# A change to a kernel

A Trainium2 kernel in raw Bass. Each change is traced through the code before it is run; then its result is given, and at the end why.

## The inputs

From the reference program:

~~~python
kernel_name = 'mk_decoder_preln_d4_seqx_r8_aa96a4'
~~~

The reference program's inputs, by name, type and shape:

~~~text
x: float32 [32, 64, 128]
ctx_1024: float32 [32, 64, 128]
L0_attn_Wq: float32 [128, 128]
L0_attn_bq: float32 [128]
L0_attn_Wk: float32 [128, 128]
L0_attn_bk: float32 [128]
L0_attn_Wv: float32 [128, 128]
L0_attn_bv: float32 [128]
L0_attn_rel_bias: float32 [31, 16]
L0_attn_Wo: float32 [128, 128]
L0_attn_bo: float32 [128]
L0_xattn_wqg: float32 [128]
L0_xattn_bqg: float32 [128]
L0_xattn_wkg: float32 [128]
L0_xattn_bkg: float32 [128]
L0_xattn_wvg: float32 [128]
L0_xattn_bvg: float32 [128]
L0_xattn_wql: float32 [128]
L0_xattn_bql: float32 [128]
L0_xattn_wkl: float32 [128]
L0_xattn_bkl: float32 [128]
L0_xattn_wvl: float32 [128]
L0_xattn_bvl: float32 [128]
L0_xattn_wp: float32 [128]
L0_xattn_bp: float32 [128]
L0_ffn_Wr: float32 [128, 8]
L0_ffn_W1: float32 [8, 128, 512]
L0_ffn_b1: float32 [8, 512]
L0_ffn_W2: float32 [8, 512, 128]
L0_ffn_b2: float32 [8, 128]
L1_attn_W_qkv: float32 [128, 3072]
L1_attn_W_o1: float32 [1024, 128]
L1_attn_W_o2: float32 [128, 128]
L1_attn_gamma: float32 [128]
L1_xattn_W_q: float32 [128, 128]
L1_xattn_W_k: float32 [128, 128]
L1_xattn_W_v: float32 [128, 128]
L1_xattn_W_o: float32 [128, 128]
L1_ffn_gate_weight: float32 [8, 128]
L1_ffn_ln_gamma: float32 [128]
L1_ffn_ln_beta: float32 [128]
L1_ffn_wi: float32 [8, 128, 512]
L1_ffn_wo: float32 [8, 512, 128]
L1_ffn_conf_w1: float32 [64, 128]
L1_ffn_conf_b1: float32 [64]
L1_ffn_conf_w2: float32 [1, 64]
L1_ffn_conf_b2: float32 [1]
L1_ffn_comp_w: float32 [1, 128]
L1_ffn_comp_b: float32 [1]
L2_attn_W_DQ: float32 [64, 8]
L2_attn_W_UQ: float32 [8, 64]
L2_attn_W_DKV: float32 [128, 8]
L2_attn_W_UKV: float32 [16, 128]
L2_attn_W_QR: float32 [64, 8]
L2_attn_W_KR: float32 [64, 8]
L2_attn_W_O: float32 [8, 8]
L2_attn_q_norm_w: float32 [8]
L2_attn_k_norm_w: float32 [8]
L2_xattn_igate_kernel: float32 [384, 4]
L2_xattn_igate_bias: float32 [4]
L2_xattn_fgate_kernel: float32 [384, 4]
L2_xattn_fgate_bias: float32 [4]
L2_xattn_outnorm_scale: float32 [128]
L2_ffn_rms_weight: float32 [128]
L2_ffn_gate_w: float32 [8, 128]
L2_ffn_w1: float32 [8, 448, 128]
L2_ffn_w2: float32 [8, 128, 448]
L2_ffn_w3: float32 [8, 448, 128]
L3_attn_Wq: float32 [128, 128]
L3_attn_Wk: float32 [128, 128]
L3_attn_Wv: float32 [128, 128]
L3_attn_Wo: float32 [128, 128]
L3_attn_bo: float32 [128]
L3_attn_rel_emb: float32 [17]
L3_xattn_Wq: float32 [128, 128]
L3_xattn_bq: float32 [128]
L3_xattn_Wk: float32 [128, 128]
L3_xattn_bk: float32 [128]
L3_xattn_Wv: float32 [128, 128]
L3_xattn_bv: float32 [128]
L3_xattn_Wo: float32 [128, 128]
L3_xattn_bo: float32 [128]
L3_ffn_n1_w: float32 [128]
L3_ffn_qkv_w: float32 [384, 128]
L3_ffn_o_w: float32 [128, 128]
L3_ffn_n2_w: float32 [128]
L3_ffn_gate_w: float32 [8, 128]
L3_ffn_up_w: float32 [512, 128]
L3_ffn_down_w: float32 [128, 512]
~~~

## The kernel

This version passes the check below. Parts that the changes do not touch are left out, as marked.

~~~python
from collections import namedtuple
from contextlib import ExitStack
import numpy as np
import concourse.bass as bass
from concourse import mybir
F32 = mybir.dt.float32
ALU = mybir.AluOpType
ACT = mybir.ActivationFunctionType
AX = mybir.AxisListType
P = 128
D = 128
B, S = 32, 64
# ... lines 13 to 20 left out
HEADS, HD = 16, 8
# ... lines 22 to 33 left out
def shape_constants():
# ... lines 35 to 39 left out
    out["head_of_row"] = (p[:, None] % 64 // HD == np.arange(HEADS // 2)[None]) * 1.0
    out["causal"] = np.where(k[None, :] <= q[:, None], 0.0, -BIG)
# ... lines 42 to 47 left out
    out["ones"] = np.ones((P, P))
# ... lines 49 to 61 left out
def pair_columns(w):
    return w.reshape(w.shape[0], HEADS // 2, 2, HD).transpose(0, 2, 1, 3).reshape(w.shape[0], D)
# ... lines 64 to 75 left out
def lay_out(i):
# ... lines 77 to 80 left out
    def attention(name, wq, wk, wv, wo):
        small[name + "_wq"], small[name + "_wk"] = wq, wk
        small[name + "_wv"], small[name + "_wo"] = pair_columns(wv), wo
# ... lines 84 to 105 left out
    tile16 = lambda w: np.tile(w, (1, HEADS))
# ... lines 107 to 111 left out
    for h in range(HEADS):
        wo[h * HD:(h + 1) * HD, h * HD:(h + 1) * HD] = i[a + "O"].T
    small["L2a_wo"] = wo
    small["L2a_qn"] = column(np.tile(i["L2_attn_q_norm_w"], HEADS))
    small["L2a_kn"] = row(np.tile(i["L2_attn_k_norm_w"], HEADS))
# ... lines 117 to 139 left out
    turned = w[:, :2 * INNER].reshape(D, 2 * HEADS, 2, 32)[:, :, ::-1].reshape(D, 2 * INNER)
    v = w[:, 2 * INNER:].reshape(D, HEADS // 4, 2, 2, WH).transpose(0, 2, 1, 3, 4).reshape(D, INNER)
# ... lines 142 to 164 left out
class Core:
    def __init__(self, nc, ctx, where, big):
# ... lines 167 to 183 left out
        self.oT = self.buf("oT", [P, GROUP])
# ... lines 185 to 189 left out
        self.row_max = self.buf("row_max", [P, NT, HEADS])
        self.row_inv = self.buf("row_inv", [P, NT, HEADS])
        self.bias0 = self.buf("bias0", [P, HEADS * S])
        self.decay3 = self.buf("decay3", [P, S])
        self.vx = self.buf("vx", [P, 2 * HT, 2, HEADS // 2, 2 * (HD + 1)])
        self.minus_half = self.buf("minus_half", [P, 2 * HEADS])
# ... lines 196 to 202 left out
        self.arena = self.buf("arena", [P, ROOMS * HEADS * S])
        self.ps = ctx.enter_context(nc.psum_tensor("ps", [P, 8, 512], F32))
# ... lines 205 to 211 left out
    def w(self, name):
        at, n, rows = self.where[name]
        return self.small[0:rows, at:at + n]
# ... lines 215 to 221 left out
class SomeTiles(Core):
    def __init__(self, c, first, end):
        own, columns = slice(first, end), slice(first * P, end * P)
        self.nt, self.own_tiles = end - first, own
        self.nc, self.where, self.small, self.big, self.ps = c.nc, c.where, c.small, c.big, c.ps
        self.halves, self.turns, self.loaded = c.halves, c.turns, c.loaded
        self.context, self.arena, self.ring = c.context, c.arena, c.ring
        self.bias0, self.decay3, self.minus_half = c.bias0, c.decay3, c.minus_half
# ... lines 230 to 233 left out
        self.hT, self.ctxT, self.oT = c.hT[:, columns], c.ctxT[:, columns], c.oT[:, columns]
# ... lines 235 to 238 left out
def bcast(ap, dim, n):
    ap = ap.unsqueeze(dim)
    shape = list(ap.shape)
    shape[dim] = n
    return ap.to_broadcast(shape)
def tok(t):
    return slice(t * P, (t + 1) * P)
# ... lines 246 to 259 left out
        var = rstd
    g.tensor_scalar(c.var_eps[:, own], var, eps, None, ALU.add).then_inc(s.var_eps, 1)
    g.wait_ge(s.var_eps, q + 1)
    g.tensor_tensor(rstd, c.var_eps[:, own], c.minus_half[:, 0:HT], ALU.pow).then_inc(s.rstd, 1)
UNIT_NORM = "stats moments var_eps rstd normed"
def unit_norm(c, k):
    places = c.norm_places[k]
    names = ["stats_of", "moments_of", "var_eps_of", "rstd_of"] + UNIT_NORM.split()
    return namedtuple("UnitNorm", names)(*places, *signals(c, UNIT_NORM))
def measure(v, m, src, u, n=1):
    for t in range(u * n, u * n + n):
        v.bn_stats(m.stats_of[:, t], src[:, t]).then_inc(m.stats, 1)
    for t in range(u * n, u * n + n):
        v.wait_ge(m.stats, t + 1)
        v.bn_aggr(m.moments_of[:, t], m.stats_of[:, t]).then_inc(m.moments, 1)
def invert(c, g, m, u, n=1):
    own = slice(u * n, u * n + n)
    g.wait_ge(m.moments, u * n + n)
    g.tensor_scalar(m.var_eps_of[:, own], m.moments_of[:, own, 1], 1e-5, None, ALU.add).then_inc(m.var_eps, 1)
    g.wait_ge(m.var_eps, u + 1)
    g.tensor_tensor(m.rstd_of[:, own], m.var_eps_of[:, own], c.minus_half[:, 0:n], ALU.pow).then_inc(m.rstd, 1)
def scale(v, m, src, dst, u, n=1):
    v.wait_ge(m.rstd, u + 1)
    for t in range(u * n, u * n + n):
        v.tensor_scalar(dst[:, t], src[:, t], m.moments_of[:, t, 0:1], m.rstd_of[:, t:t + 1],
                        ALU.subtract, ALU.mult).then_inc(m.normed, 1)
TURN = "turned_ps turned "
def turn_tensor(c, pe, ready, s, src, half=0, bank_free=None):
    for t in range(4 * half, 4 * half + 4):
        if ready is not None:
            pe.wait_ge(ready, t + 1)
        if half > 0:
            pe.wait_ge(bank_free, t - 3)
        pe.transpose(c.ps[:, t % 4, 0:P], src[:, t], c.w("ident")).then_inc(s.turned_ps, 1)
def turn_scalar(c, act, s, dst, half=0):
    for t in range(4 * half, 4 * half + 4):
        act.wait_ge(s.turned_ps, t + 1)
        act.copy(dst[:, tok(t)], c.ps[:, t % 4, 0:P]).then_inc(s.turned, 1)
def quarter(q):
    return slice(q * HT * P, (q + 1) * HT * P)
def tiles_of(q):
    return range(q * HT, (q + 1) * HT)
def norm_measure(c, v, s, src, q):
    for t in tiles_of(q):
        v.bn_stats(c.stats[:, t], src[:, t]).then_inc(s.stats, 1)
    for t in tiles_of(q):
        v.wait_ge(s.stats, t + 1)
        v.bn_aggr(c.moments[:, t], c.stats[:, t]).then_inc(s.moments, 1)
def norm_scale(c, v, s, src, dst, q, kind="mean", weight=None, shift=None):
    v.wait_ge(s.rstd, q + 1)
    for t in tiles_of(q):
        if kind == "rms":
            v.scalar_tensor_tensor(out=dst[:, t], in0=src[:, t], scalar=c.rstd[:, t:t + 1], in1=weight,
                                   op0=ALU.mult, op1=ALU.mult).then_inc(s.ready, 1)
        else:
            v.tensor_scalar(dst[:, t], src[:, t], c.moments[:, t, 0:1], c.rstd[:, t:t + 1],
                            ALU.subtract, ALU.mult).then_inc(s.scaled, 1)
    if kind == "rms":
        return
    own = slice(q * HT, (q + 1) * HT)
    v.wait_ge(s.scaled, HT * (q + 1))
    v.tensor_tensor(dst[:, own], dst[:, own], bcast(weight, 1, HT), ALU.mult).then_inc(s.weighted, 1)
    v.wait_ge(s.weighted, q + 1)
    v.tensor_tensor(dst[:, own], dst[:, own], bcast(shift, 1, HT), ALU.add).then_inc(s.ready, HT)
def store(c, out_dram):
    nc = c.nc
    c.turn_over()
    s = signals(c, "out")
    with nc.Block() as block:
        @block.sync
        def _(sp):
            sp.dma_start(out_dram, c.x[:]).then_inc(s.out, 16)
            sp.wait_ge(s.out, 16)
        @block.gpsimd
        def _(g):
            c.begin(g)
def attention(c, n, keys_from="h", mode="plain", q_scale=1.0, exp_scale=1.0, bias=False,
              out_bias=False, rms=False, loads=None):
    nc, nt = c.nc, c.nt
    quarters = nt // HT
# ... lines 340 to 346 stand in the diff
        following = unit_norm(c, 1)
    latent, sparse = mode == "latent", mode == "sparse"
    if latent:
        l = signals(c, "maps_ps copied squared sums means root step q_normed k_normed k_weighted k_added")
    if sparse:
        sp = signals(c, "row_starts top less_max summed candidates tau compared row_open open_ps count_open step "
                     "shifted_tau less_tau")
    kvT = c.hT if keys_from == "h" else c.ctxT
    src = c.hn if rms else c.h
    queries = lambda q: c.q[:, (q % 2) * 512:(q % 2 + 1) * 512]
    keys = lambda q: c.room(2)[:, (q % 2) * 512:(q % 2 + 1) * 512]
    in_ring = lambda t: slice(t % 8 * P, (t % 8 + 1) * P)
    kx = lambda t: c.room(t % 2)
    if sparse:
        places = [c.room(k) for k in (3, 4, 5, 8, 9, 10)]
        places += [c.ring[:].rearrange("p s n -> p (s n)")[:, k * 1024:(k + 1) * 1024] for k in range(2)]
        buf = lambda t: places[t]
    else:
        buf = lambda t: c.room(3 + t % 3)
    probsT = lambda t: c.room(6 + t % 2)
    of_tiles = lambda q, k: c.tiny[:, HT * q:HT * q + HT, 4 * k:4 * k + 4].rearrange("p t a b -> p t (a b)")
    sums, rms_of = (lambda t: of_tiles(t // HT, 0)[:, t % HT]), (lambda t: of_tiles(t // HT, 1)[:, t % HT])
    maps = lambda t: c.room(8, 2)[:, (t % 4) * 384:(t % 4 + 1) * 384]
    squares = lambda t: c.room(10)[:, (t % 4) * 256:(t % 4 + 1) * 256]
    scores_ps = c.ps[:, 0:2].rearrange("p m n -> p (m n)")
    maps_ps = lambda t: c.ps[:, 6 + t % 2, 0:384]
    values_ps = lambda t, u, b: c.ps[part(u), 6 + t % 2, 384 + b * 64:448 + b * 64] if latent else \
        c.ps[part(u), 7, t % HT * P + b * 64:t % HT * P + b * 64 + 64]
    o_ps = lambda t: c.ps[:, 4 + t % 2, 0:144]
# ... lines 376 to 382 stand in the diff
        if loads:
            @block.sync
            def _(sp):
                for e in range(SLOTS):
                    c.load_expert(sp, loads, e)
        @block.tensor
        def _(pe):
            def turn(q):
                if rms:
                    pe.wait_ge(r.ready, HT * (q + 1))
                if q > 0:
                    pe.wait_ge(s.q_ready, HT * q)
                for t in tiles_of(q):
                    last = pe.transpose(c.ps[:, 6, tok(t % HT)], src[:, t], c.w("ident"))
                last.then_inc(s.turned_ps, 1)
            def keys_and_queries(q):
                pe.wait_ge(s.turned, q + 1)
                if q > 0:
                    pe.wait_ge(s.vx_ready, values_taken(q))
                pe.matmul(c.ps[:, 7], c.w(n + "_wk"), kvT[:, quarter(q)], start=True, stop=True).then_inc(s.k_ps, 1)
                pe.matmul(c.ps[:, 6], c.w(n + "_wq"), c.hT[:, quarter(q)], start=True, stop=True).then_inc(s.q_ps, 1)
            def values_of(t):
                wv = c.v_of_h[:] if latent else c.w(n + "_wv")
                for b in range(2):
                    for u in range(2):
                        last = pe.matmul(values_ps(t, u, b), kvT[:, seq(t, b)], wv[:, part(u)], start=True, stop=True)
                return last
            def values(q):
                pe.wait_ge(s.keys_ready, HT * (q + 1))
                for t in tiles_of(q):
                    last = values_of(t)
                last.then_inc(s.v_ps, 1)
            def latent_maps(t):
                pe.wait_ge(s.turned, t // HT + 1)
                if t >= 2:
                    pe.wait_ge(s.vx_ready, 2 * (t - 1))
                    pe.wait_ge(l.copied, t - 1)
                if t % HT == 1 and t > 1:
                    pe.wait_ge(s.keys_ready, t - 1)
                pe.matmul(maps_ps(t), c.hT[:, tok(t)], c.q_of_h[:], start=True, stop=True)
                values_of(t).then_inc(l.maps_ps, 1)
            def latent_turn(q):
                pe.wait_ge(l.copied, HT * (q + 1))
                pe.wait_ge(s.vx_ready, values_taken(q + 1))
                pe.wait_ge(l.q_normed, HT * (q + 1))
                for t in tiles_of(q):
                    last = pe.transpose(c.ps[:, 6, tok(t % HT)], c.att[:, t], c.w("ident"))
                last.then_inc(s.q_ps, 1)
                pe.wait_ge(l.k_added, HT * (q + 1))
                for t in tiles_of(q):
                    last = pe.transpose(c.ps[:, 7, tok(t % HT)], c.hn[:, t], c.w("ident"))
                last.then_inc(s.k_ps, 1)
            def scores(t):
                pe.wait_ge(s.q_ready, t + 1)
                pe.wait_ge(s.kx_ready, t + 1)
                if t > 0:
                    pe.wait_ge(scores_read, t)
                for m in range(2):
                    for b in range(2):
                        at = t % 8 * P + b * S
                        last = pe.matmul(c.ps[part(b), m], c.q[part(m), at:at + S],
                                         kx(t)[part(m), b * 512:(b + 1) * 512], start=True, stop=True)
                last.then_inc(s.scores_ps, 1)
            def turn_probs(t):
                pe.wait_ge(s.probs_ready, t + 1)
                for k in range(2):
                    if t >= 1:
                        pe.wait_ge(s.probsT_ready, 2 * (t - 1) + k + 1)
                    for j in range(4):
                        last = pe.transpose(c.ps[:, 2 + k, j * P:(j + 1) * P],
                                            buf(t)[:, (4 * k + j) * P:(4 * k + j + 1) * P], c.w("ident"))
                    last.then_inc(s.probsT_ps, 1)
            def weigh_values(t):
                if t >= 2:
                    pe.wait_ge(s.y_added, t - 1)
                pe.wait_ge(s.vx_ready, 2 * (t + 1) if latent else 2 * (t // HT + 1))
                pe.wait_ge(s.probsT_ready, 2 * t + 2)
                for j in range(HEADS // 2):
                    for b in range(2):
                        last = pe.matmul(o_ps(t)[part(b), j * 18:(j + 1) * 18],
                                         probsT(t)[:, seq(j, b)], c.vx[:, t % 8, b, j], start=True, stop=True)
                last.then_inc(s.o_ps, 1)
            def turn_output(t):
                pe.wait_ge(s.att_ready, t + 1)
# ... lines 467 to 473 stand in the diff
                for t in tiles_of(0):
                    latent_maps(t)
                latent_turn(0)
            else:
                keys_and_queries(0)
            if sparse:
                for t in range(nt):
                    scores(t)
                    if t == 0:
                        values(0)
                        turn(1)
                        keys_and_queries(1)
                        values(1)
                pe.wait_ge(sp.row_open, 1)
                pe.matmul(c.ps[0:1, 3, 0:1], c.row_open[:], c.w("ones")[:, 0:1], start=True, stop=True)\
                    .then_inc(sp.open_ps, 1)
            for k in range(nt + lag + 2):
                ahead, step = k // HT + 1, k % HT
                if not sparse:
                    if k < nt:
                        scores(k)
                    if k == 0 and not latent:
                        values(0)
                    if ahead < quarters and step == 0:
                        turn(ahead)
                if 0 <= k - lag < nt:
                    turn_probs(k - lag)
                if 0 <= k - lag - 2 < nt:
                    turn_output(k - lag - 2)
                if 0 <= k - lag - 1 < nt:
                    weigh_values(k - lag - 1)
                if 0 <= k - lag - 2 < nt:
                    project(k - lag - 2)
                if ahead < quarters and not sparse:
                    if latent and step < 2:
                        for t in range(HT * ahead + 2 * step, HT * ahead + 2 * step + 2):
                            latent_maps(t)
                    if latent and step == 3:
                        latent_turn(ahead)
                    if not latent and step == 1:
                        keys_and_queries(ahead)
                    if not latent and step == 2:
                        values(ahead)
        @block.scalar
        def _(act):
            def take_turned(q):
                act.wait_ge(s.turned_ps, q + 1)
                act.copy(c.hT[:, quarter(q)], c.ps[:, 6]).then_inc(s.turned, 1)
            def take_keys(q):
                act.wait_ge(s.k_ps, q + 1)
                if q >= 2:
                    act.wait_ge(s.kx_ready, HT * (q - 1))
                if bias:
                    act.activation(keys(q), c.ps[:, 7], ACT.Identity, bias=c.w(n + "_bk")).then_inc(s.keys_ready, HT)
                else:
                    act.copy(keys(q), c.ps[:, 7]).then_inc(s.keys_ready, HT)
            def take_queries(q):
                act.wait_ge(s.q_ps, q + 1)
                if q >= 2:
                    act.wait_ge(s.scores_ps, HT * (q - 1))
                if bias:
                    act.wait_ge(s.bias_scaled, 1)
                    act.activation(queries(q), c.ps[:, 6], ACT.Identity, bias=c.scaled_bias[:], scale=q_scale)\
                        .then_inc(s.q_ready, HT)
                elif latent:
                    act.activation(queries(q), c.ps[:, 6], ACT.Identity, scale=c.w("L2a_qn")).then_inc(s.q_ready, HT)
                else:
                    act.copy(queries(q), c.ps[:, 6]).then_inc(s.q_ready, HT)
            def take_values(q):
                act.wait_ge(s.v_ps, q + 1)
                if q >= 2:
                    act.wait_ge(s.o_ps, HT * (q - 1))
                ring = slice(HT * (q % 2), HT * (q % 2) + HT)
                for u in range(2):
                    act.copy(c.vx[part(u), ring].rearrange("p t b j n -> p (t b) j n")[:, :, :, u * 9:u * 9 + HD],
                             c.ps[part(u), 7].rearrange("p (g j d) -> p g j d", j=HEADS // 2, d=HD))\
                        .then_inc(s.vx_ready, 1)
            def take_maps(t):
                act.wait_ge(l.maps_ps, t + 1)
                if t >= 4:
# ... lines 554 to 566 left out
            def weights(k):
                if sparse:
                    act.wait_ge(sp.less_tau, k + 1)
                else:
                    act.wait_ge(s.shifted, k + 1)
# ... lines 572 to 583 left out
            if sparse:
                for t in range(nt):
                    act.wait_ge(s.scores_ps, t + 1)
                    act.copy(buf(t), scores_ps).then_inc(s.scored, 1)
# ... lines 588 to 593 left out
            for k in range(nt + lag + 2):
# ... lines 595 to 602 left out
                t = k - lag
# ... lines 604 to 610 left out
                t = k - lag - 2
                if 0 <= t < nt:
                    act.wait_ge(s.oT_ps, t + 1)
                    if bias:
                        act.activation(c.oT[:, tok(t)], oT_ps(t), ACT.Identity, bias=c.w(n + "_bv"))\
                            .then_inc(s.oT_ready, 1)
                    else:
                        act.copy(c.oT[:, tok(t)], oT_ps(t)).then_inc(s.oT_ready, 1)
# ... lines 619 to 626 left out
                    if latent and step == 3:
                        take_queries(ahead)
                        take_keys(ahead)
                    if not latent and step == 1:
                        take_keys(ahead)
                        take_queries(ahead)
                    if not latent and step == 2:
                        take_values(ahead)
        @block.gpsimd
        def _(g):
            c.begin(g)
            if bias:
                g.tensor_scalar(c.scaled_bias[:], c.w(n + "_bq"), q_scale, None, ALU.mult)\
                    .then_inc(s.bias_scaled, 1)
            if rms:
                for q in range(2):
                    norm_gpsimd(c, g, r, 1e-6, q, "rms")
            if sparse:
                row_starts = c.room(6)[:, 0:nt * HEADS * TOP]
                g.memset(row_starts, 1.0).then_inc(sp.row_starts, 1)
                g.wait_ge(sp.row_starts, 1)
                g.memset(row_starts.rearrange("p (r k) -> p r k", k=TOP)[:, :, 0], 0.0)\
                    .then_inc(sp.row_starts, 1)
            def spread_keys(t):
                g.wait_ge(s.keys_ready, t + 1)
                if t >= 2:
                    g.wait_ge(s.scores_ps, t - 1)
                of_tile = c.room(2)[:, in_ring(t)].rearrange("p (b k) -> p b k", b=2)
                g.tensor_tensor(kx(t).rearrange("p (b h k) -> p b h k", b=2, k=S), bcast(of_tile, 2, HEADS // 2),
                                bcast(bcast(c.w("head_of_row"), 2, S), 1, 2), ALU.mult)\
                    .then_inc(s.kx_ready, 1)
            behind = nt if sparse else lag + 3
            for k in range(nt + behind):
                if k < nt:
                    spread_keys(k)
                if not rms and 0 <= k - behind < nt:
                    invert(c, g, following, k - behind)
                if rms and k % HT == 2 and k // HT + 2 < quarters:
                    norm_gpsimd(c, g, r, 1e-6, k // HT + 2, "rms")
        @block.vector
        def _(v):
            def latent_sums(t):
                v.wait_ge(l.squared, t + 1)
                v.tensor_reduce(sums(t), heads(squares(t)), AX.X, ALU.add).then_inc(l.sums, 1)
            def latent_means(q):
                v.wait_ge(l.sums, HT * (q + 1))
                mean = of_tiles(q, 0)
                v.tensor_scalar(mean, mean, 1.0 / HD, 1.1920929e-07, ALU.mult, ALU.add).then_inc(l.means, 1)
            def latent_norms(q):
                mean, inv, work = (of_tiles(q, k) for k in range(3))
                v.wait_ge(l.root, q + 1)
                v.reciprocal(inv, inv).then_inc(l.step, 1)
                v.wait_ge(l.step, 5 * q + 1)
                v.tensor_tensor(work, mean, inv, ALU.mult).then_inc(l.step, 1)
                v.wait_ge(l.step, 5 * q + 2)
                v.tensor_tensor(work, work, inv, ALU.mult).then_inc(l.step, 1)
                v.wait_ge(l.step, 5 * q + 3)
                v.tensor_scalar(work, work, -0.5, 1.5, ALU.mult, ALU.add).then_inc(l.step, 1)
                v.wait_ge(l.step, 5 * q + 4)
                v.tensor_tensor(inv, inv, work, ALU.mult).then_inc(l.step, 1)
                v.wait_ge(l.step, 5 * q + 5)
                for t in tiles_of(q):
                    v.tensor_tensor(heads(c.att[:, t]), heads(maps(t)[:, 0:D]),
                                    bcast(rms_of(t)[:, 0:HEADS], 2, HD), ALU.mult).then_inc(l.q_normed, 1)
                for t in tiles_of(q):
                    v.tensor_tensor(heads(c.hn[:, t]), heads(maps(t)[:, D:2 * D]),
                                    bcast(rms_of(t)[:, HEADS:2 * HEADS], 2, HD), ALU.mult)\
                        .then_inc(l.k_normed, 1)
                for t in tiles_of(q):
                    v.wait_ge(l.k_normed, t + 1)
                    v.tensor_tensor(c.hn[:, t], c.hn[:, t], c.w("L2a_kn"), ALU.mult).then_inc(l.k_weighted, 1)
                for t in tiles_of(q):
                    v.wait_ge(l.k_weighted, t + 1)
                    v.tensor_tensor(c.hn[:, t], c.hn[:, t], maps(t)[:, 2 * D:3 * D], ALU.add).then_inc(l.k_added, 1)
            def shift(t):
                shaped = buf(t).rearrange("p (h k) -> p h k", k=S)
                if t >= 3:
                    v.wait_ge(s.probsT_ps, 2 * (t - 2))
                ps = scores_ps.rearrange("p (h k) -> p h k", k=S)
                v.wait_ge(s.scores_ps, t + 1)
# ... lines 707 to 716 stand in the diff
                if mode != "plain":
                    values = shaped
                    v.wait_ge(s.scored, t + 1)
                v.tensor_reduce(c.row_max[:, t], values, AX.X, ALU.max).then_inc(s.max_ready, 1)
                v.wait_ge(s.max_ready, t + 1)
                v.tensor_tensor(shaped, values, bcast(c.row_max[:, t], 2, S), ALU.subtract).then_inc(s.shifted, 1)
            def normalise(t):
                o = o_ps(t).rearrange("p (h d) -> p h d", d=HD + 1)
                v.wait_ge(s.o_ps, t + 1)
                v.reciprocal(c.row_inv[:, t], o[:, :, HD]).then_inc(s.inv_ready, 1)
                v.wait_ge(s.inv_ready, t + 1)
                v.tensor_tensor(heads(c.att[:, t]), o[:, :, 0:HD], bcast(c.row_inv[:, t], 2, HD),
                                ALU.mult).then_inc(s.att_ready, 1)
            def add(t):
# ... lines 731 to 739 stand in the diff
                    .then_inc(sp.less_tau, 1)
            if rms:
                for q in range(2):
                    norm_measure(c, v, r, c.h, q)
                for q in range(2):
                    norm_scale(c, v, r, c.h, c.hn, q, "rms", c.w(n + "_n1"))
            if latent:
                for t in tiles_of(0):
                    latent_sums(t)
                latent_means(0)
                latent_norms(0)
            if sparse:
                thresholds(c, v, s, sp, buf)
            for k in range(nt + lag + 3):
                ahead, step = k // HT + 1, k % HT
                if k < nt:
                    if sparse:
                        less_threshold(k)
                    else:
                        shift(k)
                if 0 <= k - lag - 1 < nt:
                    normalise(k - lag - 1)
# ... lines 762 to 768 stand in the diff
                if latent and ahead < quarters:
                    if step in (1, 2):
                        for t in range(HT * ahead + 2 * step - 2, HT * ahead + 2 * step):
                            latent_sums(t)
                    if step == 2:
                        latent_means(ahead)
                    if step == 3:
                        latent_norms(ahead)
                if rms and ahead + 1 < quarters:
                    if step == 2:
                        norm_measure(c, v, r, c.h, ahead + 1)
                    if step == 3:
                        norm_scale(c, v, r, c.h, c.hn, ahead + 1, "rms", c.w(n + "_n1"))
def thresholds(c, v, s, sp, z):
    by_row = lambda a: a.rearrange("p (r k) -> p r k", k=TOP)
    count = c.nt * HEADS * TOP
    top, sums = by_row(c.room(7)[:, 0:count]), by_row(c.room(0)[:, 0:count])
    of_head = c.row_max[:].rearrange("p t h -> p (t h)")
    tau = c.row_inv[:].rearrange("p t h -> p (t h)")
    open_rows = c.tiny[:, 0].rearrange("p a b -> p (a b)")
    for t in range(c.nt):
        v.wait_ge(s.scored, t + 1)
        for h in range(HEADS):
            last = v.max(out=top[:, HEADS * t + h], in_=z(t)[:, h * S:(h + 1) * S])
        last.then_inc(sp.top, 1)
    v.wait_ge(sp.top, c.nt)
    v.tensor_copy(of_head, top[:, :, 0]).then_inc(s.max_ready, 1)
    v.wait_ge(s.max_ready, 1)
    v.tensor_tensor(top, top, bcast(of_head, 2, TOP), ALU.subtract).then_inc(sp.less_max, 1)
    v.wait_ge(sp.less_max, 1)
    flat = lambda a: a.rearrange("p r k -> p (r k)")
    v.wait_ge(sp.row_starts, 2)
    v.tensor_tensor_scan(flat(sums), c.room(6)[:, 0:c.nt * HEADS * TOP], flat(top), 0.0, ALU.mult, ALU.add)\
        .then_inc(sp.summed, 1)
    v.wait_ge(sp.summed, 1)
    v.scalar_tensor_tensor(out=sums, in0=sums, scalar=-1.0,
                           in1=bcast(c.w("inverse_rank")[:, 0:TOP], 1, c.nt * HEADS), op0=ALU.add,
                           op1=ALU.mult).then_inc(sp.candidates, 1)
    v.wait_ge(sp.candidates, 1)
    v.tensor_reduce(tau, sums, AX.X, ALU.max).then_inc(sp.tau, 1)
    v.wait_ge(sp.tau, 1)
    v.tensor_tensor(open_rows, top[:, :, TOP - 1], tau, ALU.is_gt).then_inc(sp.compared, 1)
    v.wait_ge(sp.compared, 1)
    v.tensor_reduce(c.row_open[:], open_rows, AX.X, ALU.max).then_inc(sp.row_open, 1)
    v.wait_ge(sp.open_ps, 1)
    v.tensor_copy(c.count_open[:], c.ps[0:1, 3, 0:1]).then_inc(sp.count_open, 1)
    v.wait_ge(sp.count_open, 1)
    open_count = v.value_load(c.count_open[0:1, 0:1], min_val=0, max_val=P)
    with v.If(open_count > 0):
        v.memset(c.room(1), 1.0).then_inc(sp.step, 1)
        v.wait_ge(sp.step, 1)
        v.memset(c.room(1).rearrange("p (h k) -> p h k", k=S)[:, :, 0], 0.0).then_inc(sp.step, 1)
        for t in range(c.nt):
            sort_rows(c, v, sp.step, t, z(t))
    v.tensor_tensor(tau, tau, of_head, ALU.add).then_inc(sp.shifted_tau, 1)
    v.wait_ge(sp.shifted_tau, 1)
def sort_rows(c, v, step, t, z):
    spare = [c.room(6), c.room(7)]
    shaped = lambda a: a.rearrange("p (h k) -> p h k", k=S)
    done = (SORT_STEPS + 4) * t + 3
    src, at = spare[1], 0
    v.tensor_tensor(shaped(src), shaped(z), bcast(c.row_max[:, t], 2, S), ALU.subtract).then_inc(step, 1)
    v.wait_ge(step, done)
    k = 2
    while k <= S:
        j = k // 2
        while j >= 1:
            dst = spare[at % 2]
            ways = 2 if k < S else 1
            cut = lambda a: a.rearrange("p (b way g s r) -> p b way g s r", way=ways, g=k // (2 * j), s=2, r=j)
            for way in range(ways):
                for side in range(2):
                    op = ALU.max if side == way else ALU.min
                    last = v.tensor_tensor(cut(dst)[:, :, way, :, side], cut(src)[:, :, way, :, 0],
                                           cut(src)[:, :, way, :, 1], op)
            at += 1
            last.then_inc(step, 1)
            v.wait_ge(step, done + at)
            src = dst
            j //= 2
# ... lines 849 to 852 left out
    v.scalar_tensor_tensor(out=shaped(src), in0=shaped(sums), scalar=-1.0,
                           in1=bcast(c.w("inverse_rank"), 1, HEADS), op0=ALU.add, op1=ALU.mult)\
        .then_inc(step, 1)
    v.wait_ge(step, done + at + 2)
    v.tensor_reduce(c.row_inv[:, t], shaped(src), AX.X, ALU.max).then_inc(step, 1)
    v.wait_ge(step, done + at + 3)
def channel_attention(c):
    nc = c.nc
    c.turn_over()
    s = signals(c, "q_scaled q_ready k0_scaled k1_scaled k0_ready k1_ready v_ready scores_ps max_ready shifted "
                "exp_ready sum_ready inv_ready weights_ready spread turned_ps turned y_ps doubled summed "
                "biased")
# ... lines 865 to 881 left out
    with nc.Block() as block:
        @block.tensor
        def _(pe):
# ... lines 885 to 905 left out
            for t in range(HT):
                for b in range(2):
                    for i in range(2):
                        last = pe.matmul(c.ps[part(b), 6, tok(t)], vT[i][:, seq(t, b)],
                                         blocks_of[:, (8 * b + 2 * t + i) * P:(8 * b + 2 * t + i + 1) * P],
                                         start=(i == 0), stop=(i == 1))
            last.then_inc(s.y_ps, 1)
        @block.scalar
        def _(act):
# ... lines 915 to 917 left out
            act.wait_ge(s.shifted, 1)
# ... lines 919 to 928 left out
        def _(v):
# ... lines 930 to 938 left out
            v.tensor_tensor(score, score_ps, bcast(stat(0), 3, 32), ALU.subtract).then_inc(s.shifted, 1)
# ... lines 940 to 951 left out
            v.wait_ge(s.y_ps, 1)
# ... lines 953 to 959 left out
            v.tensor_tensor(c.x[:], c.x[:], bcast(c.w("L0x_bp"), 1, HT), ALU.add).then_inc(s.biased, 1)
            v.wait_ge(s.biased, 1)
# ... lines 962 to 977 left out
def experts(c, n, top, gated):
# ... lines 979 to 1002 left out
    with nc.Block() as block:
# ... lines 1004 to 1009 left out
        def _(pe):
            def turn(q):
# ... lines 1012 to 1015 left out
                for t in tiles_of(q):
                    last = pe.transpose(c.ps[:, 4 + q % 2, tok(t % HT)], src[:, t], c.w("ident"))
# ... lines 1018 to 1034 left out
            def down(i):
# ... lines 1036 to 1038 left out
                for q in range(HT):
                    for j in range(chunks):
                        last = pe.matmul(c.ps[:, 4 + i % 2, tok(q)], hidden(i)[:, j, tok(q)],
                                         down_w(i, j), start=(j == 0), stop=(j == chunks - 1))
                last.then_inc(s.down_ps, 1)
            def turn_weights(q):
                if q > 0:
                    pe.wait_ge(s.wT_ready, q)
                for t in tiles_of(q):
                    last = pe.transpose(c.ps[0:E, 6, tok(t % HT)], T[:, t, 3], c.w("ident"))
                last.then_inc(s.wT_ps, 1)
            def weigh_b2(q):
# ... lines 1051 to 1053 left out
                for t in tiles_of(q):
                    last = pe.matmul(c.ps[:, 7, tok(t % HT)], wT[:, tok(t)], c.w("L0f_b2"), start=True, stop=True)
# ... lines 1056 to 1062 left out
            for t in range(NT):
                pe.wait_ge(s.turned, t // HT + 1)
                pe.matmul(c.ps[:, ps_small, t * E:(t + 1) * E], c.hT[:, tok(t)],
                          c.w(n + ("_wr" if n == "L0f" else "_gate")), start=True, stop=True)\
                    .then_inc(s.logits_ps, 1)
            for i in range(PASSES):
                if i < PASSES - 1:
                    up(i + 1)
                if n == "L1f" and i == 1:
                    pe.wait_ge(s.before_ready, 1)
                    ranks = by_expert(c.ps[:, 6, 0:NT * E].rearrange("p (t e) -> p t e", e=E))
                    pe.matmul(ranks, c.w("ones"), up_to_tile, start=True, stop=False)
# ... lines 1075 to 1135 left out
        def _(v):
# ... lines 1137 to 1210 left out
            for i in range(PASSES):
# ... lines 1212 to 1219 left out
                for j, t in enumerate(tiles_of(q)):
                    if e > 0:
                        v.wait_ge(s.added, HT * (i - QUARTERS) + j + 1)
                    v.scalar_tensor_tensor(out=c.x[:, t], in0=c.ps[:, 4 + i % 2, tok(j)],
# ... lines 1224 to 1237 left out
def rotary_attention(c):
# ... lines 1239 to 1241 left out
    s = signals(c, "turned_ps turned plain_ps by_cos by_sin q_rotated k_rotated v_ps v_ready scores_ps "
                "scored max_ready shifted exp_ready sum_ready inv_ready probs_ready probsT_ps "
                "probsT_ready o_ps o_ready mid_ps mid_ready y_ps y_ready weighted added")
# ... lines 1245 to 1257 left out
    with nc.Block() as block:
# ... lines 1259 to 1263 left out
        def _(pe):
            for q in range(QUARTERS):
                for t in tiles_of(q):
                    last = pe.transpose(c.ps[:, q, tok(t % HT)], c.h[:, t], c.w("ident"))
# ... lines 1268 to 1270 left out
            def project(t, i):
# ... lines 1272 to 1274 left out
                elif i == 1 and t > 0:
                    pe.wait_ge(s.scored, t)
                elif i >= 2:
                    pe.wait_ge(s.by_sin, UNITS * t + i - 1)
                for m in range(2):
                    for j in range(4 * half, 4 * half + 4):
                        at = (2 * m + k) * INNER + j * P
                        last = pe.matmul(c.ps[:, pair(t, i) + m, (j % 4) * P:(j % 4 + 1) * P],
                                         w[:, at:at + P], c.hT[:, tok(t)], start=True, stop=True)
# ... lines 1284 to 1333 left out
            def project_mid(t):
                pe.wait_ge(s.mid_ready, t + 1)
                pe.matmul(c.ps[:, 7, 0:P], c.oT[:, tok(t)], c.w("L1_wo2"), start=True, stop=True)\
                    .then_inc(s.y_ps, 1)
# ... lines 1338 to 1353 left out
        def _(act):
# ... lines 1355 to 1357 left out
            for k in range(NT + 3):
                if 0 <= k - 3 < NT:
                    act.wait_ge(s.y_ps, k - 2)
# ... lines 1361 to 1367 left out
                if 0 <= t < NT:
                    act.wait_ge(s.shifted, t + 1)
# ... lines 1370 to 1384 left out
                act.activation(c.oT[:, tok(t)], c.ps[:, 6, 0:P], ACT.Relu).then_inc(s.mid_ready, 1)
# ... lines 1386 to 1398 left out
        def _(v):
# ... lines 1400 to 1409 left out
            def mask(t):
# ... lines 1411 to 1413 left out
                v.tensor_tensor(by_position(probs(t)), by_position(scores_ps(t)), bcast(c.w("causal"), 1, HEADS),
                                ALU.add).then_inc(s.scored, 1)
            def less_max(t):
                shaped = by_position(probs(t))
                v.wait_ge(s.scored, t + 1)
                v.tensor_reduce(c.row_max[:, t], shaped, AX.X, ALU.max).then_inc(s.max_ready, 1)
                v.wait_ge(s.max_ready, t + 1)
                v.tensor_tensor(shaped, shaped, bcast(c.row_max[:, t], 2, S), ALU.subtract).then_inc(s.shifted, 1)
            def normalise(t):
                shaped = by_position(probs(t))
                v.wait_ge(s.exp_ready, t + 1)
                v.tensor_reduce(c.row_max[:, t], shaped, AX.X, ALU.add).then_inc(s.sum_ready, 1)
# ... lines 1426 to 1428 left out
                v.tensor_tensor(shaped, shaped, bcast(c.row_inv[:, t], 2, S), ALU.mult).then_inc(s.probs_ready, 1)
# ... lines 1430 to 1457 left out
def matrix_lstm(c):
# ... lines 1459 to 1461 left out
    s = signals(c, TURN + "gates_ps gates_ready magnitude exp_ready log_ready floor log_f "
                "decay_ps decay input spread level_ps masked max_ready shifted weights_ready top floor_exp "
# ... lines 1464 to 1478 left out
    with nc.Block() as block:
# ... lines 1480 to 1485 left out
        def _(pe):
            for half in range(2):
                turn_tensor(c, pe, None, s, c.h, half, s.turned)
            for t in range(LT):
                pe.wait_ge(s.turned, t + 1)
                for m, (src, gate) in enumerate(((c.hT, c.w("L2x_g0")), (c.ctxT, c.gate_of_ctx[:]))):
                    last = pe.matmul(c.ps[:, 7, t * 8:t * 8 + 8], src[:, tok(t)], gate,
# ... lines 1493 to 1532 left out
        def _(act):
# ... lines 1534 to 1539 left out
            act.wait_ge(s.shifted, 1)
# ... lines 1541 to 1560 left out
        def _(v):
# ... lines 1562 to 1573 left out
            v.tensor_copy(T(13), c.ps[:, 7, 64:64 + LT * 4].rearrange("p (t h) -> p t h", t=LT)).then_inc(s.decay, 1)
            v.wait_ge(s.decay, 1)
# ... lines 1576 to 1582 left out
            for t in range(LT):
                last = v.tensor_tensor(weights[:, t], c.ps[:, 4 + t // 2, (t % 2) * 256:(t % 2 + 1) * 256]
                                       .rearrange("p (h k) -> p h k", k=S), bcast(c.w("causal"), 1, H4), ALU.add)
# ... lines 1586 to 1591 left out
            last.then_inc(s.shifted, 1)
# ... lines 1593 to 1613 left out
            for t in range(LT):
                for u in range(2):
                    last = v.tensor_tensor(hs[:, t, u::2], c.ps[:, 2 * (t // 4) + u, tok(t % 4)]
# ... lines 1617 to 1648 left out
def gated_mlp(c):
# ... lines 1650 to 1655 left out
    with nc.Block() as block:
        @block.tensor
        def _(pe):
            def turn(q):
# ... lines 1660 to 1662 left out
                for t in tiles_of(q):
                    last = pe.transpose(c.ps[:, 4 + q % 2, tok(t % HT)], c.hn[:, t], c.w("ident"))
# ... lines 1665 to 1672 left out
            def down(q):
# ... lines 1674 to 1676 left out
                for t in tiles_of(q):
                    for j in range(HC):
                        last = pe.matmul(c.ps[:, 4 + q % 2, tok(t % HT)], hidden(q)[:, j, tok(t % HT)],
# ... lines 1680 to 1687 left out
            for t in range(NT):
                pe.wait_ge(s.turned, t // HT + 1)
                pe.matmul(c.ps[:, 7, t * E:(t + 1) * E], c.hT[:, tok(t)], c.w("L3f_gate"), start=True,
# ... lines 1691 to 1722 left out
        def _(v):
# ... lines 1724 to 1752 left out
            for q in range(QUARTERS):
                v.wait_ge(s.down_ps, q + 1)
                for j, t in enumerate(tiles_of(q)):
                    v.scalar_tensor_tensor(out=c.h[:, t], in0=c.ps[:, 4 + q % 2, tok(j)],
# ... lines 1757 to 1761 left out
def prepare(c, x_dram, ctx_dram, dram_small, dram_big):
# ... lines 1763 to 1766 left out
    with nc.Block() as block:
# ... lines 1768 to 1791 left out
        def _(pe):
# ... lines 1793 to 1804 left out
            for q in range(QUARTERS):
                if q >= 2:
                    pe.wait_ge(s.ctxT, q - 1)
                for t in tiles_of(q):
                    last = pe.transpose(c.ps[:, 5 + q % 2, tok(t % HT)], c.ctx_tok[:, t], c.w("ident"))
# ... lines 1810 to 1816 left out
        def _(v):
# ... lines 1818 to 1826 left out
            for q in range(4):
                v.tensor_copy(by_head[:, :, q * 16:(q + 1) * 16].rearrange("p h k -> p k h"),
                              table[:, q, :, 0:HEADS])
                v.tensor_copy(c.decay3[:, q * 16:(q + 1) * 16], table[:, q, :, HEADS])
# ... lines 1831 to 1846 left out
STAGES = {
    "L0a": lambda c: attention(c, "L0a", mode="bias", q_scale=HD ** -0.5, bias=True, out_bias=True),
# ... lines 1849 to 1853 left out
    "L2a": lambda c: attention(c, "L2a", mode="latent", exp_scale=HD ** -0.5, loads="L2f"),
    "L2x": lambda c: by_parts(c, 2 * HT, matrix_lstm),
    "L2f": lambda c: experts(c, "L2f", 2, True),
    "L3a": lambda c: attention(c, "L3a", mode="decay", exp_scale=HD ** -0.5, out_bias=True),
    "L3x": lambda c: by_parts(c, 2 * HT, lambda c: attention(c, "L3x", "ctx", mode="sparse", q_scale=HD ** -0.5,
                                                             bias=True, out_bias=True)),
    "L3f": lambda c: (attention(c, "L3f", mode="causal", exp_scale=HD ** -0.5, rms=True),
# ... lines 1861 to 1889 left out
~~~

## The check

Each version is built for the chip and then run in the instruction-level simulator with its race detector on. The run must end, and the outputs must be finite and agree with the reference within bounds. A version can fail by a data race, a semaphore race, a deadlock, NaN or inf, wrong values, a read of memory that it has not written, or a refusal by the build. The simulator fills memory that was never written with NaN and refuses most reads of bytes that still belong to an earlier tile.

## Change 1, to the kernel above

~~~diff
--- before.py
+++ after.py
@@ -340,7 +340,7 @@
     c.turn_over()
     s = signals(c, "turned_ps turned q_ps k_ps v_ps q_ready keys_ready vx_ready kx_ready scores_ps factored scored "
                 "max_ready shifted probs_ready probsT_ps probsT_ready o_ps inv_ready att_ready oT_ps "
-                "oT_ready y_ps y_added biased bias_scaled")
+                "oT_ready y_ps y_added bias_scaled")
     if rms:
         r = signals(c, NORM)
     else:
@@ -376,7 +376,7 @@
     oT_ps = lambda t: c.ps[:, 4 + t % 2, 256:256 + P]
     y_ps = lambda t: c.ps[:, 4 + t % 2, 384:384 + P]
     heads = lambda a: a.rearrange("p (h d) -> p h d", d=HD)
-    scores_read = s.shifted if mode == "plain" else s.factored if mode == "decay" else s.scored
+    scores_read = s.shifted if mode == "plain" else s.scored
     values_taken = lambda q: 2 * HT * q if latent else 2 * q
     lag = 1 if mode in ("sparse", "bias") else 2
     with nc.Block() as block:
@@ -467,7 +467,9 @@
                 pe.transpose(oT_ps(t), c.att[:, t], c.w("ident")).then_inc(s.oT_ps, 1)
             def project(t):
                 pe.wait_ge(s.oT_ready, t + 1)
-                pe.matmul(y_ps(t), c.oT[:, tok(t)], c.w(n + "_wo"), start=True, stop=True)\
+                if out_bias:
+                    pe.matmul(y_ps(t), c.w("ones")[0:1], c.w(n + "_bo")[0:1], start=True, stop=False)
+                pe.matmul(y_ps(t), c.oT[:, tok(t)], c.w(n + "_wo"), start=not out_bias, stop=True)\
                     .then_inc(s.y_ps, 1)
             turn(0)
             if latent:
@@ -707,10 +709,9 @@
                 if mode == "bias":
                     v.tensor_tensor(buf(t), scores_ps, c.bias0[:], ALU.add).then_inc(s.scored, 1)
                 elif mode == "decay":
-                    v.tensor_tensor(shaped, ps, bcast(c.decay3[:], 1, HEADS), ALU.mult).then_inc(s.factored, 1)
+                    v.tensor_tensor(ps, ps, bcast(c.decay3[:], 1, HEADS), ALU.mult).then_inc(s.factored, 1)
                     v.wait_ge(s.factored, t + 1)
-                    v.tensor_tensor(shaped, shaped, bcast(c.w("causal"), 1, HEADS), ALU.add)\
-                        .then_inc(s.scored, 1)
+                    v.tensor_tensor(shaped, ps, bcast(c.w("causal"), 1, HEADS), ALU.add).then_inc(s.scored, 1)
                 elif mode != "plain":
                     v.tensor_tensor(shaped, ps, bcast(c.w("causal"), 1, HEADS), ALU.add).then_inc(s.scored, 1)
                 values = ps
@@ -731,9 +732,6 @@
                 x = c.h if rms else c.x
                 v.wait_ge(s.y_ps, t + 1)
                 v.tensor_tensor(x[:, t], x[:, t], y_ps(t), ALU.add).then_inc(s.y_added, 1)
-                if out_bias:
-                    v.wait_ge(s.y_added, t + 1)
-                    v.tensor_tensor(x[:, t], x[:, t], c.w(n + "_bo"), ALU.add).then_inc(s.biased, 1)
             def less_threshold(t):
                 shaped = buf(t).rearrange("p (h k) -> p h k", k=S)
                 v.tensor_tensor(shaped, shaped, bcast(c.row_inv[:, t], 2, S), ALU.subtract)\
@@ -762,7 +760,7 @@
                 if 0 <= k - lag - 2 < nt:
                     add(k - lag - 2)
                     if not rms:
-                        v.wait_ge(s.biased if out_bias else s.y_added, k - lag - 1)
+                        v.wait_ge(s.y_added, k - lag - 1)
                         measure(v, following, c.x, k - lag - 2)
                 if not rms and 0 <= k - lag - 3 < nt:
                     scale(v, following, c.x, c.h, k - lag - 3)
~~~

### Trace

1. The diff, hunk by hunk.
 - `signals(...)` in `attention` loses `biased`.
 - `scores_read` becomes `s.scored` for decay mode as well. It gates PE writes to banks 0 and 1.
 - `project(t)` gains a K=1 matmul of `ones[0:1]` by `_bo[0:1]` into `y_ps(t)`, bank 4+t%2, columns 384:512. The `_wo` matmul then has `start=not out_bias`.
 - `shift(t)` in decay mode writes its product back to `ps` (banks 0 and 1) instead of `shaped`, then adds `causal` from `ps` into `shaped`.
 - `add(t)` loses the bias addition on `x[:, t]` and its wait.
 - The wait before `measure` becomes `s.y_added` in all cases.

2. The removed signal. Does any printed line in `attention` still name `s.biased`? The two uses were in `add` and before `measure`, and both are gone. `channel_attention` makes its own `biased` in its own `signals`. `factored` stays in the list and is still incremented and waited on. Some ACT lines are left out; nothing printed suggests that they use `biased`.

3. Decay, operands. `v.tensor_tensor(ps, ps, bcast(c.decay3[:], 1, HEADS), ALU.mult)` has one PSUM input and one SBUF input. Its output is fp32 in PSUM. The Trainium skill's page "PSUM — Partial Sum Buffer" allows VectorE one PSUM tensor input and 4-byte writes, so both limits are kept. The shapes are [128, 16, 64] for both: `scores_ps` is 2 x 512 = 1024 columns, and `decay3` is [128, 64] broadcast over 16 heads. Input and output have the same access pattern, so every element is written where it was read, with no shifted overlap. The second op again has one PSUM input and `causal` in SBUF.

4. Decay, ordering on VectorE. At t=0 the wait is `scores_ps >= 1`, the multiply raises `factored` to 1, `v.wait_ge(s.factored, 1)` passes, and the add raises `scored` to 1. At t=5 the values are 6, 6 and 6. At the last tile, t=nt-1, all are nt. The read-after-write on PSUM is therefore behind a semaphore. `tensor_reduce` then reads `shaped` after `v.wait_ge(s.scored, t + 1)`, because the mode is not plain.

5. Decay, against PE. Could `scores(t+1)` overwrite banks 0 and 1 while the second op still reads them? `scores(1)` waits on `scores_read >= 1`, now `s.scored`, which rises only when the add out of `ps` completes. The old choice, `s.factored`, would have left exactly that read open, but the hunk moved it. For t=5, `scores(5)` waits for `scored >= 5`, which tile 4 supplies. The DVE write of tile 4 lies before the `factored` wait and so before `scored`. `scores` uses `start=True` on each matmul, so the data VectorE left in PSUM is overwritten, not accumulated. Does this slower release form a cycle? `scored(t)` needs `scores_ps(t)` and, for t>=3, `probsT_ps >= 2(t-2)`. For t=3 that is 2, from `turn_probs(0)`, issued at k=2 with lag 2, before `scores(3)` at k=3. That wait already preceded both old DVE ops, so no new edge closes a loop.

6. Write-after-read on `buf(t)`. The first op no longer writes it; the second does. The wait on `probsT_ps` stands above both, so the reuse of slot t%3 is still gated.

7. The new matmul's operands. `c.w("ones")` is [128, 128] and `[0:1]` is [1, 128]: K=1, M=128. `c.w(n + "_bo")[0:1]` is [1, 128]: N=128. Is row 0 of `_bo` the whole bias? The old line added `c.w(n + "_bo")` directly to `x[:, t]`, a [token, feature] tile, so each partition held all 128 features. The output [128, 128] is then `1 * bo[n]` for every token, the same orientation as `y_ps`. Both operands start at partition 0. `ones` is a constant in the shared `small` buffer, reached through `self.small`/`self.where` in both `Core` and `SomeTiles`. The load lines in `prepare` are left out; `ones` is already used elsewhere, and no printed line makes it arrive later than `ident`.

8. Accumulation flags. The first matmul has `start=True`: it clears the bits of the entire bank 4+t%2 over four quadrants, then overwrites 384:512 and sets their bits. The second has `start=False` and adds there. Is another PE instruction between them able to clear the bits? They are adjacent in `project`, and the skill's "TensorE: Matmul & The Clock Gate" says MATMULs start and complete in program order. Clearing hurts only a group left open in that bank. `o_ps(t)` matmuls each have `start=True, stop=True`, and `oT_ps(t)` is a transpose; neither is mid-accumulation. Data in columns 0:384 is not cleared.

9. Without out_bias (such as latent, and the rms causal call) `start=not out_bias` is True, as before. With it, the pair gives bo + oT.T @ wo, the sum that the removed DVE op used to complete.

10. Bank collisions of the earlier bias write. It stands after `pe.wait_ge(s.oT_ready, t + 1)`, so the ACT copy out of `oT_ps(t)` is complete. `att_ready >= t+1`, taken in `turn_output(t)`, covers DVE's reads of `o_ps(t)`. The previous tenant `y_ps(t-2)` is covered by `weigh_values(t)`: for t=2, `y_added >= 1`; for t=5, `>= 4`. While `project(t)` runs, DVE may be in `normalise(t+1)`, which uses bank 4+(t+1)%2, the other bank. Row groups: the K=1 product uses the low rows and the full product includes them; both are ordered on the PE queue.

11. Removed DVE addition. `add(t)` waits for `y_ps >= t+1`, raised only by the second matmul. Then `v.wait_ge(s.y_added, k - lag - 1)` with t=k-lag-2 is `y_added >= t+1`. In bias mode with lag 1: k=3, t=0, wait for 1; the last, k=nt+2, t=nt-1, wait for nt. `measure` therefore reads finished `x[:, t]`. PE's `y_added` waits keep their counts, since the removed op never raised that semaphore.

12. Weighing. No fault emerges from the printed lines. The riskiest new access is the in-place PSUM product, closed by `scores_read` being `s.scored`; next is the two-step group in `y_ps`, closed by adjacency and by no open group in the bank. The rounding order changes slightly, far below any usual bound. A residue of risk remains in the unseen loading lines. The forecast is a pass.

Verdict before the run: it passes the check (chance of passing: 93 in 100).

### Result

The version passed the check. It also gave the right result on a Trainium2 chip.

## Why change 1 passed

A near version failed with a data race:

~~~text
PsumBankConflict: PSUM bank conflict (core 0): PE WRITE(ps) and the earlier Activation READ(ps) both use PSUM bank 4, partitions 0-31, and nothing orders them: the earlier instruction is Activation instruction #24 and engine PE is only synchronized with Activation instructions through #19.
Prior Instruction I-1166 : ACT Activation wait:S[signal_0_20]>=1 out=[dt.float32@oT_set:[[2048, 128], [1, 128]]] in=[dt.float32@ps_set+2304:[[4096, 128], [1, 128]], dt.float32@small_set+2807:[[10064, 128], [1, 1]], 1, 0] func=ActivationFunctionType.Identity  update:S[signal_0_21]++1
[cut]
~~~

From that version to this one:

~~~diff
--- before.py
+++ after.py
@@ -467,7 +467,7 @@
                 pe.transpose(oT_ps(t), c.att[:, t], c.w("ident")).then_inc(s.oT_ps, 1)
             def project(t):
+                pe.wait_ge(s.oT_ready, t + 1)
                 if out_bias:
                     pe.matmul(y_ps(t), c.w("ones")[0:1], c.w(n + "_bo")[0:1], start=True, stop=False)
-                pe.wait_ge(s.oT_ready, t + 1)
                 pe.matmul(y_ps(t), c.oT[:, tok(t)], c.w(n + "_wo"), start=not out_bias, stop=True)\
                     .then_inc(s.y_ps, 1)
~~~

The easiest break is in `project(t)`. The added bias matmul writes `y_ps(t)`, columns 384:512 of bank 4+t%2, while `oT_ps(t)`, columns 256:384 of that bank, is being copied out by ACT. `pe.wait_ge(s.oT_ready, t + 1)` stands before both matmuls, so PE writes `y_ps(t)` only after that copy.

The near version put the bias matmul above this wait. Its message names an ACT Activation reading `ps_set+2304`, which is bank 4, column 256, hence `oT_ps` of an even tile, against a PE write in bank 4. The columns are disjoint; the bank is shared. The part of the message shown does not print the PE instruction, but the two versions differ only in where the wait stands, and the bias matmul is the only PE write that the move leaves outside it. The skill's PSUM page gives the rule: order accesses by bank and quadrant, not by address.

The pair then accumulates correctly: `start=True` on the bias, `start=not out_bias` (False) on the adjacent `_wo` matmul, and the increment only on the second.

In decay mode the product now stays in `ps`, so banks 0 and 1 are still read by the `causal` addition. `scores_read` now picks `s.scored`, raised after that read. With `s.factored` kept, `scores(t+1)` could race it (not run).

The trace in hindsight. The forecast was right. Step 10 decided it: it places the bias write after `oT_ready` and so after the ACT copy, exactly what the near version lacked. Step 5 closes the second real risk. Recounted: `scores(5)` needs `scored >= 5`; `shift(3)` needs `probsT_ps >= 2`; `weigh_values(5)` needs `y_added >= 4`; the last `measure` wait is nt.

Step 12 ranks the `ps` product as riskiest; the near run shows the bank entry in `project` was an equal trap. Step 10 settles the K=1 and K=128 row groups by queue order, and the right result on the chip agrees with that for this kernel. Steps 2 and 7 leaned on left-out ACT and loading lines, settled by the pass.

To carry over. When a bias is folded in as an extra first matmul of a group, check that the waits guarding the bank, including those for another engine reading other columns of it, stand before that new matmul. When an intermediate stays in PSUM longer, check that the signal releasing the bank follows its last read.
